# A change to a kernel

A Trainium2 kernel in raw Bass. Each change is traced through the code before it is run; then its result is given, and at the end why.

## The inputs

From the reference program:

~~~python
kernel_name = 'mk_xattn_ffn_d1_seqx_r8_1e18ba'
~~~

The reference program's inputs, by name, type and shape:

~~~text
x: float32 [4, 512, 128]
ctx_768: float32 [4, 77, 96]
L0_xattn_Wq: float32 [128, 128]
L0_xattn_bq: float32 [128]
L0_xattn_Wkv: float32 [256, 96]
L0_xattn_bkv: float32 [256]
L0_xattn_Wo: float32 [128, 128]
L0_xattn_bo: float32 [128]
L0_ffn_gate_w: float32 [8, 128]
L0_ffn_wg: float32 [8, 512, 128]
L0_ffn_wu: float32 [8, 512, 128]
L0_ffn_wd: float32 [8, 128, 512]
~~~

## The kernel

This version passes the check below. Parts that the changes do not touch are left out, as marked.

~~~python
from contextlib import ExitStack
import concourse.bass as bass
from concourse import mybir
ALU = mybir.AluOpType
ACT = mybir.ActivationFunctionType
F32 = mybir.dt.float32
F32R = mybir.dt.float32r
BF16 = mybir.dt.bfloat16
U32 = mybir.dt.uint32
X = mybir.AxisListType.X
P = 128
B, L, D = 4, 512, 128
LT = L // P
NT = B * LT
M, C = 77, 96
H, DH = 16, 8
G = 4
QD = H // G
E, I, TOPK = 8, 512, 2
IC = I // P
EPS = 1e-5
SCALE = float(DH) ** -0.5
ROW_HI, ROW_LO, ROW_KLO, ROW_MAX = 0, 8, 16, 24
PARTS = 3
AT_MAX, ROWS = 96, 104
SPAN = B * L + P
TILES = B * L * TOPK // P + E - 1
DUMMY = TILES - B * L * TOPK // P
ROWW = D + 2
RET = B * L * TOPK
LAST = TILES - 1
BEFORE = 5
STAGED = 4
WARM = 24
FILL = {("X", 0): 4, ("P", 0): 8, ("R", 0, 0, 0): 15, ("R", 0, 0, 2): 4, ("R", 0, 0, 3): 2, ("R", 0, 1, 0): 1,
        ("R", 0, 1, 1): 2, ("T", 0, 0): 5, ("R", 0, 2, 2): 2, ("R", 0, 3, 0): 9, ("O", 0, 1): 2, ("R", 2, 0, 3): 3,
        ("X", 3): 1, ("R", 3, 0, 1): 2, ("O", 1, 1): 4, ("R", 3, 0, 3): 1, ("Y", 2): 5, ("A", 3): 2}
PHASE_AT = (0, 8, 16, TILES)
PHASE_BATCHES = (2, 3, 4)
for _n in range(2):
    assert (PHASE_BATCHES[_n] * L * TOPK - E * (P - 1)) // P >= PHASE_AT[_n + 1]
AHEAD = (PHASE_BATCHES[1] * L * TOPK + E * (P - 1)) // P
PHASE_MAX = max(b - a for a, b in zip(PHASE_AT, PHASE_AT[1:]))
EULER = 2.718281828459045
YR = 4
PLAN = """
M:0 CV:0 XL:1 R1:0 NV:0 M:1 KP:0 R1:1 XL:2 QC:0 N:1 X:0 P:0 KP:1 KP:2 VP:0 KP:3 KB:0 KB:1 KB:2 KL:1,0 Q:0,0 R:0,0,0
R:0,0,1 R:0,0,2 Q:0,1 KL:1,3 Q:0,2 Q:0,3 R:0,0,3 R:0,1,0 R:0,1,1 R:0,1,2 R:0,1,3 R:0,2,0 WD:0 KL:1,1 CP:0 X:1 CC:0
T:0,0 R:0,2,1 R:0,2,2 R:0,2,3 VC:0 KL:3,3 QC:1 KV:2,0 KL:2,3 KB:3 P:1 KL:1,2 Q:1,0 Q:1,1 Q:1,2 R:0,3,0 R:0,3,1 R:0,3,2
R:0,3,3
S:0,0
S:0,1 T:0,1
# ... lines 53 to 104 left out
def xattn_moe(nc, x, ctxT, wq, bq, stack, wk, wv, wo, bo, gateT, wgu, wd, low, out):
    xg = nc.dram_tensor("xg", (E * SPAN + DUMMY * P, ROWW), F32, kind="Internal").ap()
    yr = nc.dram_tensor("yr", (RET + P, D), F32, kind="Internal").ap()
    with ExitStack() as ctx:
        def sb(name, shape, dt=F32):
            return ctx.enter_context(nc.sbuf_tensor(name, shape, dt))
        def sem(name):
            return ctx.enter_context(nc.semaphore(name))
# ... lines 113 to 126 left out
        KS, KS_AT = QD * (B - 1) * G * M, E * 2 * 2 * I - QD * (B - 1) * G * M
        wd_s = sb("wd_s", [P, E, IC * D])
        ident = sb("ident", [P, P])
        before = sb("before", [P, P], BF16)
# ... lines 131 to 143 left out
        qparts = sb("qparts", [P, PARTS, L], F32R)
        qhi, qlo, qhi_twin = qparts[:, 0], qparts[:, 1], qparts[:, 2]
        Q_AT = 4
# ... lines 147 to 150 left out
        def keys(b):
            return ks[:, :, b] if b < B - 1 else ks_last[:]
# ... lines 153 to 156 left out
        ER = 4
# ... lines 158 to 160 left out
        an = sb("an", [P, LT, 2, 2 * G, DH])
        anT = sb("anT", [D, L])
        x2_even = sb("x2_even", [P, 2, LT, D])
        x2 = [x2_even[:, 0], xb[:, 1], x2_even[:, 1], xb[:, 3]]
# ... lines 165 to 170 left out
        yb = xs[:].rearrange("p t k w -> p (t k w)")[:, 0:NT * TOPK * D].rearrange("p (t k d) -> p t k d", k=TOPK, d=D)
# ... lines 172 to 186 left out
        base = sb("base", [P, E])
# ... lines 188 to 208 left out
        pad_at = sb("pad_at", [1, E], U32)
        padrow = sb("padrow", [P, ROWW])
        warm = sb("warm", [P, 1])
        xt = xb[:, 0].rearrange("p t d -> p (t d)")[:, 0:2 * ROWW].rearrange("p (n w) -> p n w", n=2)
        ysb = sb("ysb", [P, YR, D])
        ehi, elo = qs[1][:, 0, 0:2 * P].rearrange("p (n m) -> p n m", n=2), qs[1][:, 1, 0:2 * P].rearrange("p (n m) -> p n m", n=2)
        meta = sb("meta", [P, TILES, 2])
        sg, hid, hT = qt, osb, xnT
        ridx = sb("ridx", [P, YR], U32)
        work = [ctx.enter_context(nc.psum_tensor(f"work{n}", [P, 512], F32)) for n in range(3)]
        opv = ctx.enter_context(nc.psum_tensor("opv", [P, 512], F32))
        st = ctx.enter_context(nc.psum_tensor("st", [P, G, 512], F32))
        s_x = [sem(f"s_xin{b}") for b in range(B)]
        s_wk = sem("s_wk"); s_wkr = sem("s_wkr"); s_wq = sem("s_wq"); s_wvo = sem("s_wvo"); s_wv = sem("s_wv"); s_wgu = [sem(f"s_wgu{e}") for e in range(E)]; s_wd = sem("s_wd")
        s_id = sem("s_id"); s_cst = sem("s_cst"); s_pool = sem("s_pool")
        s_dve = sem("s_dve")
        s_stat1 = sem("s_stat1"); s_rstd1 = sem("s_rstd1"); s_xn = [sem(f"s_xn{b}") for b in range(B)]; s_xb = [sem(f"s_xb{b}") for b in range(B)]
        s_kps = sem("s_kps"); s_kr = sem("s_kr"); s_ksr = sem("s_ksr"); s_mask = sem("s_mask")
        s_ks = sem("s_ks")
# ... lines 228 to 238 left out
        s_disp = [sem(f"s_disp{b}") for b in range(B)]; s_out = sem("s_out")
        s_warm = sem("s_warm"); s_pad = sem("s_pad"); s_padw = sem("s_padw"); s_tab = sem("s_tab")
        s_ld = [sem(f"s_ld{n}") for n in range(2)]
        s_meta = sem("s_meta")
        s_t = sem("s_t"); s_eT = sem("s_eT"); s_elo = sem("s_elo"); s_whi = [sem(f"s_whi{e}") for e in range(E)]; s_wlo = [sem(f"s_wlo{e}") for e in range(E)]; s_gate = sem("s_gate"); s_up = sem("s_up")
        s_silu = sem("s_silu"); s_hid = sem("s_hid"); s_h = sem("s_h"); s_hT = sem("s_hT")
        s_d = sem("s_d"); s_y = sem("s_y")
        s_ret = [sem(f"s_ret{n}") for n in range(YR)]
        s_ks3 = [sem(f"s_ks3_{b}") for b in range(B)]; s_vpz = sem("s_vpz"); s_one = sem("s_one"); s_padz = sem("s_padz"); s_end = sem("s_end"); s_second = [sem(f"s_second{b}") for b in range(B)]
        s_yb = [sem(f"s_yb{n}") for n in range(B + 1)]
        s_fin = sem("s_fin")
        PAIRS = H // 2
        last = B - 1
        HALVES = (slice(0, LT // 2), slice(LT // 2, LT))
        steps = [(kind,) + tuple(int(n) for n in at.split(",")) for kind, at in (word.split(":") for word in PLAN.split())]
        tail = set(steps[steps.index(("L", -1)):])
        reader = {"X": (s_xnT, lambda b: b + 1), "P": (s_qlo, lambda b: b + 1),
                  "R": (s_mx, lambda b, i, lt: NT * b + LT * i + lt + 1), "T": (s_nm, lambda b, hf=0: b + 2 if b else hf + 1),
                  "O": (s_an, lambda b, h: 2 * b + h + 1), "A": (s_anT, lambda b: b + 1),
# ... lines 258 to 261 left out
        for n, s in enumerate(uses):
            bank[s] = 2 if s in tail else n % 3
            earlier[s] = held[bank[s]]
            held[bank[s]] = s
        def read_out(eng, s):
            if s:
                who, value = reader[s[0]]
                eng.wait_ge(who, value(*s[1:]))
        free = [[s for s in uses if bank[s] == n][-1] for n in range(2)]
        def claim(eng, s):
            read_out(eng, earlier[s])
            return work[bank[s]]
        FIRST, STOP, UNROLL = PHASE_AT[2] + 2, LAST - 4, 4
        assert (STOP - FIRST) % UNROLL == 0 and UNROLL % YR == 0
        def pipeline(eng, step):
            with eng.Fori(0, (STOP - FIRST) // UNROLL) as i:
                for c in range(UNROLL):
                    step(UNROLL * i + FIRST + c, FIRST + c)
            for t in range(STOP, LAST + 3):
                step(t, t)
        def down_bank(c):
            return work[0] if c == LAST + 1 else work[1]
        def store(eng, n, b, part=slice(0, LT)):
            eng.wait_ge(s_fin, 2 * n + 2)
            eng.dma_start(out[b].rearrange("(p t) d -> p t d", p=P)[:, part], x2[b][:, part]).then_inc(s_out, 16)
        def at_least(eng, s, value):
            if not isinstance(value, int) or value > 0:
                eng.wait_ge(s, value)
        block = ctx.enter_context(nc.Block())
        @block.sync
        def _(sp):
            def load_x(b):
                sp.dma_start(xb[:, b], x[b].rearrange("(p t) d -> p t d", p=P)).then_inc(s_x[b], 16)
            def load_wgu(e):
                sp.dma_start(wgu_s[:, e % STAGED, :], wgu[e]).then_inc(s_wgu[e], 16)
# ... lines 297 to 299 left out
            for s in steps:
# ... lines 301 to 306 left out
                        sp.wait_ge(s_wlo[b - STAGED], 1)
                    load_wgu(b)
                elif kind == "WD":
                    for e in range(2 * b, 2 * b + 2):
                        sp.dma_start(wd_s[:, e, :], wd[e]).then_inc(s_wd, 16)
                elif kind == "PD":
                    sp.wait_ge(s_pad, 1)
                    sp.dma_start(xg[E * SPAN:E * SPAN + P * DUMMY, :].rearrange("(n p) w -> p n w", p=P),
                                 padrow[:, None, :].to_broadcast([P, DUMMY, ROWW])).then_inc(s_padw, 16)
                elif kind == "Q":
                    i = s[2]
                    sp.wait_ge(s_qlo, b + 1)
                    sp.wait_ge(s_qtwin, b + 1)
                    if b >= 2:
                        sp.wait_ge(s_s, PAIRS * (b - 2) + 2 * i + 2)
                    sp.dma_start(qs[b % 2][0:AT_MAX, i, :].bitcast(F32), qparts[G * DH * i:G * DH * i + G * DH].bitcast(F32)).then_inc(s_qs[i], 16)
                elif kind == "T" and b == 0:
                    hf = s[2]
                    sp.wait_ge(s_nm, hf + 1)
# ... lines 326 to 333 left out
            blocks = xg.rearrange("(n p) w -> n p w", p=P)
            def load(t, c):
                blk = sp.value_load(tile_block[0:1, bass.ds(t, 1)], min_val=0, max_val=E * SPAN // P + DUMMY - 1)
                at_least(sp, s_t, t - 1)
                at_least(sp, s_meta, t - 1)
                sp.dma_start(xt[:, c % 2, :],
                             blocks[bass.ds(blk, 1)].rearrange("a p w -> (a p) w")).then_inc(s_ld[c % 2], 16)
            def pads(first, count):
                sp.wait_ge(s_end, 1)
                for e in range(first, first + count):
                    at = sp.value_load(pad_at[0:1, e:e + 1], min_val=e * SPAN, max_val=e * SPAN + B * L)
                    sp.dma_start(xg[bass.ds(at, P), :], padrow[:]).then_inc(s_padw, 16)
            for t in range(FIRST):
                if t == PHASE_AT[0]:
                    sp.wait_ge(s_tab, 1)
                    sp.wait_ge(s_x2, 1)
                    for b in range(PHASE_BATCHES[0]):
                        sp.wait_ge(s_disp[b], 16 * LT * TOPK)
                elif t == PHASE_AT[1]:
                    sp.wait_ge(s_tab, 2)
                    sp.wait_ge(s_disp[2], 16 * LT * TOPK)
                elif PHASE_AT[2] - 4 <= t < PHASE_AT[2]:
                    pads(2 * (t - PHASE_AT[2] + 4), 2)
                elif t == PHASE_AT[2]:
                    sp.wait_ge(s_tab, 3)
                    sp.wait_ge(s_disp[3], 16 * LT * TOPK)
                    sp.wait_ge(s_padw, 16 * (E + 1))
                load(t, t)
            with sp.Fori(FIRST // 2, (TILES - 1) // 2) as i:
                for c in range(2):
                    load(2 * i + c, FIRST + c)
            load(LAST, LAST)
            def returned(tiles):
                for n in range(YR):
                    sp.wait_ge(s_ret[n], 16 * ((tiles + YR - 1 - n) // YR))
            def load_y(b, part=slice(0, LT)):
                to = slice(LT * b + part.start, LT * b + part.stop)
                sp.dma_start(yb[:, to].rearrange("p t k d -> p t (k d)"),
                             yr[TOPK * L * b:TOPK * L * (b + 1), :].rearrange("(p t k) d -> p t (k d)", p=P, k=TOPK)[:, part]).then_inc(s_yb[b + part.start // 2], 16)
            returned(AHEAD)
            for b in range(B - 1):
                load_y(b)
            returned(TILES)
            for part in HALVES:
                load_y(B - 1, part)
            for n, part in enumerate(HALVES):
                store(sp, B - 1 + n, B - 1, part)
            sp.wait_ge(s_out, 16 * (B + 1))
        @block.gpsimd
        def _(pool):
            pool.memset(ident[:], 0.0).then_inc(s_pool, 1)
            pool.memset(before[:], 1.0).then_inc(s_pool, 1)
            pool.wait_ge(s_pool, 1)
            pool.affine_select(out=ident[:], in_=ident[:], compare_op=ALU.not_equal, fill=1.0, base=0,
                               pattern=[[-1, P]], channel_multiplier=1).then_inc(s_id, 1)
            pool.memset(negpow[:], -0.5).then_inc(s_pool, 1)
            def rstd_1(b):
                pool.wait_ge(s_stat1, b + 1)
                pool.wait_ge(s_pool, 3)
                pool.tensor_tensor(rstd1[:, b], ve1[:, b], negpow[:], ALU.pow).then_inc(s_rstd1, 1)
            def rstd_2(b):
                pool.wait_ge(s_stat2, b + 1)
                if b:
                    pool.wait_ge(s_xs, b)
                pool.tensor_tensor(rstd2[:], ve2[:], negpow[:], ALU.pow).then_inc(s_rstd2, 1)
            def values_one():
                pool.memset(vp[:], 0.0).then_inc(s_vpz, 1)
                pool.wait_ge(s_vpz, 1)
                for j in range(2):
                    pool.memset(vp[:, :, :, j, :, 16 * j + DH:16 * j + DH + 1], 1.0).then_inc(s_one, 1)
            def pad_rows():
                pool.memset(padrow[:], 0.0).then_inc(s_padz, 1)
                pool.wait_ge(s_padz, 1)
                pool.iota(padrow[:, D + 1:D + 2], [[0, 1]], base=RET, channel_multiplier=1,
                          allow_small_or_imprecise_dtypes=True).then_inc(s_pad, 1)
            def constants():
                pool.wait_ge(s_pool, 2)
                pool.affine_select(out=before[:], in_=before[:], compare_op=ALU.is_gt, fill=0.0, base=0,
                                   pattern=[[1, P]], channel_multiplier=-1).then_inc(s_cst, 1)
                pool.memset(ones[:], 1.0).then_inc(s_cst, 1)
                pool.iota(lane[:], [[1, E]], base=0, channel_multiplier=0,
                          allow_small_or_imprecise_dtypes=True).then_inc(s_cst, 1)
                pool.iota(head[:], [[SPAN, E]], base=0, channel_multiplier=0,
                          allow_small_or_imprecise_dtypes=True).then_inc(s_cst, 1)
                pool.iota(ret_row[:].rearrange("p (b t) k -> p b t k", b=B), [[TOPK * L, B], [TOPK, LT], [1, TOPK]], base=0, channel_multiplier=TOPK * LT,
                          allow_small_or_imprecise_dtypes=True).then_inc(s_cst, 1)
                pool.iota(base[:], [[SPAN, E]], base=0, channel_multiplier=0,
                          allow_small_or_imprecise_dtypes=True).then_inc(s_cst, 1)
                pool.iota(steps128[:], [[P, NT]], base=0, channel_multiplier=0,
                          allow_small_or_imprecise_dtypes=True).then_inc(s_cst, 1)
                pool.iota(tile_no[:], [[1, TILES]], base=0, channel_multiplier=0,
                          allow_small_or_imprecise_dtypes=True).then_inc(s_cst, 1)
                pool.memset(one16[:], 1.0).then_inc(s_cst, 1)
                pool.memset(used[:], 0.0).then_inc(s_cst, 1)
                pool.memset(starts[:, 2 * E:], float(E * (SPAN // P))).then_inc(s_cst, 1)
                pool.iota(spans[:, 0:2 * E].rearrange("a (n e) -> a n e", n=2), [[0, 2], [SPAN // P, E]], base=0, channel_multiplier=0,
                          allow_small_or_imprecise_dtypes=True).then_inc(s_cst, 1)
                pool.memset(taken[:], 0.0).then_inc(s_cst, 1)
                pool.memset(euler[:], EULER).then_inc(s_cst, 1)
            def second(b):
                tb = slice(LT * b, LT * b + LT)
                pool.wait_ge(s_xs, b + 1)
                pool.tensor_copy(xs[:, tb, 1, 0:D], xs[:, tb, 0, 0:D]).then_inc(s_second[b], 1)
            def dispatch(b, n):
                t, k = LT * b + n // TOPK, n % TOPK
                if n == 0:
                    pool.wait_ge(s_second[b], 1)
                    pool.wait_ge(s_prob, b + 1)
                    pool.wait_ge(s_row, b + 1)
                pool.indirect_dma_start(out=xg, out_offset=bass.IndirectOffsetOnAxis(ap=row[:, t, k:k + 1], axis=0),
                                        in_=xs[:, t, k, :], in_offset=None).then_inc(s_disp[b], 16)
            last_row = pool.to_reg(RET - 1)
            def step(t, c):
                if c >= 2:
                    slot = (c - 2) % YR
                    pool.wait_ge(s_y, t - 1)
                    pool.nop(nofuse=True)
                    pool.indirect_dma_start(out=yr, out_offset=bass.IndirectOffsetOnAxis(ap=ridx[:, slot:slot + 1], axis=0),
                                            in_=ysb[:, slot, :], in_offset=None,
                                            bounds_check=last_row, oob_is_err=False).then_inc(s_ret[slot], 16)
            for s in steps:
                kind = s[0]
                b = s[1]
# ... lines 457 to 473 left out
                elif kind == "XB":
                    pool.wait_ge(s_wvo, 16 * 3)
                    pool.wait_ge(s_xn[b], 1)
                    pool.tensor_tensor(xb[:, b], xb[:, b], bo_s[:, None, :].to_broadcast([P, LT, D]), ALU.add).then_inc(s_xb[b], 1)
                elif kind == "KL":
                    i = s[2]
                    pool.wait_ge(s_ksr, i + 1)
                    pool.wait_ge(s_mask, 2)
                    pool.tensor_tensor(keys(b)[0:ROWS, i], kr[0:ROWS, i, None, M * b:M * b + M].bitcast(F32).to_broadcast([ROWS, G, M]),
                                       mask[0:ROWS, :, None].to_broadcast([ROWS, G, M]), ALU.mult).then_inc(s_ks3[b], 1)
                elif kind == "LP":
                    pool.wait_ge(s_whi[b], 1)
# ... lines 486 to 490 left out
                elif kind == "GX":
                    pool.wait_ge(s_gap, b + 1)
                    pool.wait_ge(s_cst, 14)
                    pool.tensor_tensor(gexp[:], euler[:], gap[:], ALU.pow).then_inc(s_gexp, 1)
                elif kind == "D":
                    dispatch(b, s[2])
                elif kind == "L":
                    step(b, b)
            pipeline(pool, step)
        @block.tensor
        def _(pe):
            pe.wait_ge(s_id, 1)
            def fill(count, to=st[:, 3]):
                for n in range(count):
                    nc.tensor.transpose(to[:, 0:P], ident[:], ident[:])
            down_expert = [pe.alloc_register(f"down_expert{n}") for n in range(2)]
            expert = {}
            def step(t, c):
                if c == -1:
                    read_out(pe, free[0])
                elif c == 0:
                    pe.wait_ge(s_e, PAIRS * B)
                    pe.wait_ge(s_wd, 16 * E)
                    for e in range(E):
                        pe.wait_ge(s_wlo[e], 1)
                elif c == 1:
                    pe.wait_ge(s_osb, 2 * B)
                elif c == 2:
                    read_out(pe, free[1])
                if c in PHASE_AT[:-1]:
                    pe.wait_ge(s_tab, PHASE_AT.index(c) + 1)
                if 0 <= c <= LAST:
                    e = pe.value_load(tile_expert[0:1, bass.ds(t, 1)], min_val=0, max_val=E - 1)
                    expert[c] = e
                    pe.wait_ge(s_elo, t + 1)
                    for n, done in ((0, s_gate), (1, s_up)):
                        whi_e, wlo_e = (w[:, bass.ds(e, 1), I * n:I * n + I].rearrange("p a n -> p (a n)") for w in (whi, wlo))
                        nc.tensor.matmul(st[:, 2 * n + c % 2, :], ehi[:, c % 2, :], whi_e, start=True, stop=False)
                        nc.tensor.matmul(st[:, 2 * n + c % 2, :], ehi[:, c % 2, :], wlo_e, start=False, stop=False)
                        nc.tensor.matmul(st[:, 2 * n + c % 2, :], elo[:, c % 2, :], whi_e, start=False, stop=True).then_inc(done, 1)
                if c + 1 <= LAST:
                    pe.wait_ge(s_ld[(c + 1) % 2], 8 * (t + 1 - (c + 1) % 2) + 16)
                    nc.tensor.transpose(work[0][:, 0:P], xt[:, (c + 1) % 2, 0:D], ident[:]).then_inc(s_t, 1)
                if 1 <= c <= LAST + 1:
                    pe.wait_ge(s_hid, t)
                    at_least(pe, s_hT, t - 1)
                    for n in range(IC):
                        last = nc.tensor.transpose(opv[:, P * n:P * n + P], hid[:, (c + 1) % 2, P * n:P * n + P], ident[:])
                    last.then_inc(s_h, 1)
                if c >= 2:
                    if isinstance(t, int) and STOP <= c < STOP + 2:
                        down_e = pe.value_load(tile_expert[0:1, t - 2:t - 1], min_val=0, max_val=E - 1)
                    elif not isinstance(t, int) and c < FIRST + 2:
                        down_e = bass.RuntimeValue.of_register_unchecked(down_expert[c % 2], min_val=0, max_val=E - 1)
                    else:
                        down_e = expert[c - 2]
                    pe.wait_ge(s_hT, t - 1)
                    at_least(pe, s_y, t - 3 if c > LAST else t - 2)
                    for n in range(IC):
                        last = nc.tensor.matmul(down_bank(c)[:, 0:D], hT[:, c % 2, P * n:P * n + P],
                                                wd_s[:, bass.ds(down_e, 1), D * n:D * n + D].rearrange("p a n -> p (a n)"),
                                                start=(n == 0), stop=(n == IC - 1))
                    last.then_inc(s_d, 1)
                if c in (FIRST - 2, FIRST - 1, FIRST + UNROLL - 2, FIRST + UNROLL - 1):
                    pe.reg_mov(down_expert[c % 2], e)
            fill(WARM)
            for s in steps:
# ... lines 558 to 564 left out
                elif kind == "KP":
                    i = s[1]
                    pe.wait_ge(s_wkr, i + 1)
                    nc.tensor.matmul(st[0:AT_MAX, i, 0:B * M], wk_r[:, i].rearrange("c g d n -> c (g d n)"), ctxT_s[:], start=True, stop=True).then_inc(s_kps, 1)
                elif kind == "VP":
                    pe.wait_ge(s_wk, 16 * 4)
                    pe.wait_ge(s_wv, 16 * 2)
                    for n in range(B):
                        last = nc.tensor.matmul(opv[0:M, D * n:D * n + D], ctxT_s[:, M * n:M * n + M], wv_s[:], start=True, stop=True)
                    last.then_inc(s_vps, 1)
                elif kind == "X":
                    pe.wait_ge(s_xn[b], 1)
# ... lines 577 to 583 left out
                elif kind == "R":
# ... lines 585 to 590 left out
                    nc.tensor.matmul(w[:, 0:G * M], qs[b % 2][0:AT_MAX, i, P * lt:P * lt + P],
                                     keys(b)[0:AT_MAX, i].rearrange("p g m -> p (g m)"), start=True, stop=True).then_inc(s_l, 1)
                elif kind == "T":
                    pe.wait_ge(s_nmp, b + 2 if b else s[2] + 1)
                    rows = slice(0, 2 * H) if b else slice(H * s[2], H * s[2] + H)
                    for t in range(LT):
                        last = nc.tensor.transpose(w[0:rows.stop - rows.start, P * t:P * t + P],
                                                   nmp[:, b % 2, t].bitcast(F32).rearrange("p a h -> p (a h)")[:, rows], ident[:])
                    last.then_inc(s_nt, 1)
                elif kind == "S":
                    n = PAIRS * b + s[2]
# ... lines 602 to 608 left out
                    for g in range(2 * (n % 2), 2 * (n % 2) + 2):
                        last = nc.tensor.matmul(st[0:M, g, :], keys(b)[0:ROWS, i, g, :], qs[b % 2][0:ROWS, i, :], start=True, stop=True)
                    last.then_inc(s_s, 1)
                elif kind == "V":
                    i = s[2]
# ... lines 614 to 618 left out
                    for g in range(G):
                        last = nc.tensor.matmul(opv[32 * g:32 * g + 32, :], vp[:, b, i // 2, i % 2, g, :],
                                                ex[:, (2 * n + g // 2) % ER, g % 2, :], start=(i % 2 == 0), stop=(i % 2 == 1),
                                                tile_position=(0, 32 * g))
                    last.then_inc(s_pv, 1)
                elif kind == "O":
                    hf = s[2]
                    pe.wait_ge(s_osb, 2 * b + hf + 1)
                    for t in range(LT):
                        last = nc.tensor.transpose(w[:, P * t:P * t + P], osb[:, hf, P * t:P * t + P], ident[:])
                    last.then_inc(s_ot, 1)
                elif kind == "A":
                    pe.wait_ge(s_an, 2 * (b + 1))
                    for t in range(LT):
                        last = nc.tensor.transpose(w[:, P * t:P * t + P],
                                                   an[:, t].rearrange("p a b d -> p (a b d)"), ident[:])
                    last.then_inc(s_at, 1)
                elif kind == "W":
                    if b == 0:
                        pe.wait_ge(s_wvo, 16 * 3)
                    pe.wait_ge(s_anT, b + 1)
                    for t in range(LT):
                        last = nc.tensor.matmul(w[:, P * t:P * t + P], anT[:, P * t:P * t + P], wo_s[:], start=True, stop=True)
                    last.then_inc(s_wo, 1)
                elif kind == "Y":
                    pe.wait_ge(s_xs, b + 1)
                    for t in range(LT):
                        last = nc.tensor.transpose(w[:, P * t:P * t + P], xs[:, LT * b + t, 0, 0:D], ident[:])
                    last.then_inc(s_x2t, 1)
                elif kind == "G":
                    pe.wait_ge(s_x2T, b + 1)
                    for t in range(LT):
                        last = nc.tensor.matmul(w[:, E * t:E * t + E], x2T[:, P * t:P * t + P], gateT_s[:], start=True, stop=True)
                    last.then_inc(s_g, 1)
                elif kind == "K":
                    pe.wait_ge(s_chosen, b + 1)
                    pe.wait_ge(s_cst, 14)
                    nc.tensor.matmul(w[:, 0:LT * E], before[:], chosen[:].rearrange("p t e -> p (t e)"), start=True, stop=False)
                    for t in range(LT - 1):
                        nc.tensor.matmul(w[:, E * (t + 1):LT * E], ones[:],
                                         chosen[:, t:t + 1, :].to_broadcast([P, LT - 1 - t, E]),
                                         start=False, stop=(t == LT - 2))
                    for t in range(LT):
                        last = nc.tensor.matmul(w[:, LT * E:LT * E + E], ones[:], chosen[:, t, :],
                                                start=(t == 0), stop=(t == LT - 1))
                    last.then_inc(s_rk, 1)
            pipeline(pe, step)
        @block.scalar
        def _(act):
            def high_part(e):
                act.wait_ge(s_wgu[e], 16)
                if e == 0:
                    act.wait_ge(s_ks, QD)
                    for b in range(1, B):
                        act.wait_ge(s_ks3[b], QD)
                elif e == Q_AT or (e + 1) * 4 * I > KS_AT:
                    act.wait_ge(s_s, PAIRS * (B - 1))
                nc.scalar.copy(whi[:, e], wgu_s[:, e % STAGED]).then_inc(s_whi[e], 1)
            def step(t, c):
                if c == -1:
                    act.wait_ge(s_s, PAIRS * B)
                if 0 <= c <= LAST:
                    act.wait_ge(s_gate, t + 1)
                    at_least(act, s_hid, t - 1)
                    nc.scalar.activation(sg[:, c % 2, :], st[:, c % 2, :], ACT.Silu).then_inc(s_silu, 1)
                if c + 1 <= LAST:
                    act.wait_ge(s_t, t + 2)
                    at_least(act, s_up, t)
                    nc.scalar.copy(ehi[:, (c + 1) % 2, :], work[0][:, 0:P]).then_inc(s_eT, 1)
                if c == -1:
                    act.wait_ge(s_pad, 1)
                    nc.scalar.activation(warm[:], padrow[:, 0:1], ACT.Silu).then_inc(s_warm, 1)
                if 1 <= c <= LAST + 1:
                    act.wait_ge(s_h, t)
                    at_least(act, s_d, t - 2)
                    nc.scalar.copy(hT[:, (c + 1) % 2, :], opv[:]).then_inc(s_hT, 1)
# ... lines 695 to 705 left out
            for s in steps:
# ... lines 707 to 709 left out
                if kind == "KP":
                    i = s[1]
                    act.wait_ge(s_kps, i + 1)
                    nc.scalar.copy(kr[0:AT_MAX, i, :], st[0:AT_MAX, i, 0:B * M]).then_inc(s_kr, 1)
                elif kind == "VC":
                    act.wait_ge(s_vps, 1)
                    act.wait_ge(s_one, 2)
                    for hf in range(2):
                        for j in range(2):
                            last = nc.scalar.copy(vp[:, :, hf, j, :, 16 * j:16 * j + DH],
                                                  opv[0:M, :].rearrange("m (b q g d) -> m b q g d", b=B, q=QD, g=G)[:, :, 2 * hf + j])
                    last.then_inc(s_vp, 1)
                elif kind == "E":
                    high_part(b)
# ... lines 724 to 748 left out
                elif kind == "S":
                    n = PAIRS * b + s[2]
                    act.wait_ge(s_s, n + 1)
                    if n >= ER:
                        act.wait_ge(s_pv, (n - ER) // 2 + 1)
                    nc.scalar.activation(ex[:, n % ER], st[0:M, 2 * (n % 2):2 * (n % 2) + 2, :], ACT.Exp, scale=SCALE).then_inc(s_e, 1)
                elif kind == "V" and s[2] % 2 == 1:
                    hf = s[2] // 2
# ... lines 757 to 760 left out
                elif kind == "A":
                    act.wait_ge(s_at, b + 1)
                    if b:
                        act.wait_ge(s_wo, b)
                    nc.scalar.copy(anT[:], w[:]).then_inc(s_anT, 1)
                elif kind == "Y":
                    act.wait_ge(s_x2t, b + 1)
                    if b:
                        act.wait_ge(s_g, b)
                    nc.scalar.copy(x2T[:], w[:]).then_inc(s_x2T, 1)
                elif kind == "G" and b < B - 1:
                    act.wait_ge(s_gap, b + 1)
                    nc.scalar.activation(gexp[:], gap[:], ACT.Exp).then_inc(s_gexp, 1)
            pipeline(act, step)
            for b in range(B - 1):
                store(act, b, b)
        @block.vector
        def _(dve):
            chain = [0]
            def link(ins):
                chain[0] += 1
                ins.then_inc(s_dve, 1)
                dve.wait_ge(s_dve, chain[0])
            V = nc.vector
            def stats1(b):
                dve.wait_ge(s_x[b], 16)
                for t in range(LT):
                    ins = V.bn_stats(stat[:, t, :], xb[:, b, t, :])
                link(ins)
                for t in range(LT):
                    ins = V.bn_aggr(mv1[:, b, t, :], stat[:, t, :])
                link(ins)
                V.tensor_scalar(ve1[:, b], mv1[:, b, :, 1], EPS, None, ALU.add).then_inc(s_stat1, 1)
            def norm1(b):
                dve.wait_ge(s_stat1, b + 1)
                dve.wait_ge(s_rstd1, b + 1)
                for t in range(LT):
                    ins = V.tensor_scalar(xn[:, b, t, :], xb[:, b, t, :], mv1[:, b, t, 0:1], rstd1[:, b, t:t + 1],
                                          ALU.subtract, ALU.mult)
                ins.then_inc(s_xn[b], 1)
            def low_part(e):
                dve.wait_ge(s_whi[e], 1)
                V.tensor_tensor(wlo[:, e], wgu_s[:, e % STAGED], whi[:, e].bitcast(F32), ALU.subtract).then_inc(s_wlo[e], 1)
            def add_returned(b, part, n):
                dve.wait_ge(s_yb[n], 16)
                for k in range(TOPK):
                    V.tensor_tensor(x2[b][:, part], x2[b][:, part], yb[:, LT * b + part.start:LT * b + part.stop, k, :], ALU.add).then_inc(s_fin, 1)
                    dve.wait_ge(s_fin, 2 * n + k + 1)
            def step(t, c):
                if c + 1 <= LAST:
                    dve.wait_ge(s_eT, t + 2)
                    at_least(dve, s_up, t)
                    V.tensor_tensor(elo[:, (c + 1) % 2, :], work[0][:, 0:P], ehi[:, (c + 1) % 2, :].bitcast(F32), ALU.subtract).then_inc(s_elo, 1)
                if 0 <= c <= LAST:
                    dve.wait_ge(s_silu, t + 1)
                    dve.wait_ge(s_up, t + 1)
                    at_least(dve, s_h, t - 1)
                    V.tensor_tensor(hid[:, c % 2, :], st[:, 2 + c % 2, :], sg[:, c % 2, :], ALU.mult).then_inc(s_hid, 1)
                if c >= 2:
                    dve.wait_ge(s_d, t - 1)
                    slot = (c - 2) % YR
                    at_least(dve, s_ret[slot], 16 // YR * (t - 2 - slot))
                    dve.wait_ge(s_meta, t - 1)
                    V.tensor_copy(ridx[:, slot:slot + 1], meta[:, bass.ds(t - 2, 1), 1])
                    V.tensor_scalar(ysb[:, slot, :], down_bank(c)[:, 0:D], meta[:, bass.ds(t - 2, 1), 0], None, ALU.mult).then_inc(s_y, 1)
                if c + 1 <= LAST:
                    dve.wait_ge(s_ld[(c + 1) % 2], 8 * (t + 1 - (c + 1) % 2) + 16)
                    V.tensor_copy(meta[:, bass.ds(t + 1, 1), :].rearrange("p a w -> p (a w)"), xt[:, (c + 1) % 2, D:D + 2]).then_inc(s_meta, 1)
            def blocks_in(out, js, whole):
                sizes = steps128[:, 1:js + 1] if whole else steps128[:, 0:js]
                link(V.tensor_tensor(more[:, :, 0:js], count[:, :, None].to_broadcast([1, E, js]),
                                     sizes[:, None, :].to_broadcast([1, E, js]), ALU.is_ge if whole else ALU.is_gt))
                link(V.tensor_reduce(out, more[:, :, 0:js], X, ALU.add))
            def table(p):
                js = PHASE_BATCHES[p] * L // P
                link(V.tensor_tensor(count[:], head[0:1, :], base[0:1, :], ALU.subtract))
                if p < 2:
                    if p == 1:
# ... lines 839 to 854 left out
            def table_end(p):
# ... lines 856 to 871 left out
                V.tensor_scalar(tile_expert[:, first:first + n], expf[:, 0:n], float(E - 1), None, ALU.min)
                V.tensor_tensor(tile_block[:, first:first + n], blkf[:, 0:n], tile_no[:, 0:n], ALU.add).then_inc(s_tab, 1)
            V.memset(kr[AT_MAX:ROWS].rearrange("p n m -> p (n m)").bitcast(F32), 1.0).then_inc(s_mask, 1)
            dve.wait_ge(s_id, 1)
            V.tensor_reduce(low_row[0:AT_MAX], ident[0:AT_MAX, PARTS - 1:AT_MAX:PARTS], X, ALU.add, negate=True)
            V.tensor_reduce(mask[0:AT_MAX], ident[0:AT_MAX, 0:AT_MAX].rearrange("p (g r) -> p g r", g=G), X, ALU.add)
            link(V.tensor_reduce(mask[AT_MAX:ROWS], ident[AT_MAX:ROWS, AT_MAX:ROWS].rearrange("p (g n) -> p g n", g=G), X, ALU.add))
            V.nop(nofuse=True).then_inc(s_mask, 1)
            for s in steps:
                kind = s[0]
# ... lines 882 to 890 left out
                elif kind == "XV":
                    dve.wait_ge(s_wvo, 16 * 3)
                    dve.wait_ge(s_xn[b], 1)
                    V.tensor_tensor(xb[:, b], xb[:, b], bo_s[:, None, :].to_broadcast([P, LT, D]), ALU.add).then_inc(s_xb[b], 1)
                elif kind == "SV":
                    tb = slice(LT * b, LT * b + LT)
# ... lines 897 to 939 left out
                elif kind == "O":
                    hf = s[2]
                    dve.wait_ge(s_ot, 2 * b + hf + 1)
                    if b and hf == 0:
                        dve.wait_ge(s_at, b)
                    o = w[:].rearrange("p (t h c) -> p t h c", t=LT, h=2 * G)
                    link(V.reciprocal(rd[:, hf], o[:, :, :, DH]))
                    V.tensor_tensor(an[:, :, hf], o[:, :, :, 0:DH],
                                    rd[:, hf][:, :, :, None].to_broadcast([P, LT, 2 * G, DH]), ALU.mult).then_inc(s_an, 1)
                elif kind == "W":
                    dve.wait_ge(s_wo, b + 1)
                    dve.wait_ge(s_xb[b], 1)
                    V.tensor_tensor(x2[b], w[:].rearrange("p (t d) -> p t d", t=LT), xb[:, b], ALU.add).then_inc(s_x2, 1)
                elif kind == "M2":
                    dve.wait_ge(s_x2, b + 1)
# ... lines 955 to 960 left out
                    if b:
                        dve.wait_ge(s_rstd2, b)
                    V.tensor_scalar(ve2[:], mv2[:, :, 1], EPS, None, ALU.add).then_inc(s_stat2, 1)
                elif kind == "N2":
                    dve.wait_ge(s_rstd2, b + 1)
# ... lines 966 to 986 left out
                elif kind == "G2":
# ... lines 988 to 990 left out
                    link(ins)
                    V.tensor_tensor(chosen[:], pick[:, 0], pick[:, 1], ALU.add).then_inc(s_chosen, 1)
                elif kind == "G3":
                    dve.wait_ge(s_gexp, b + 1)
# ... lines 995 to 999 left out
                elif kind == "K":
                    dve.wait_ge(s_rk, b + 1)
                    link(V.tensor_tensor(pos[:], w[:, 0:LT * E].rearrange("p (t e) -> p t e", t=LT),
                                         head[:, None, :].to_broadcast([P, LT, E]), ALU.add))
                    V.tensor_tensor(head[:], head[:], w[:, LT * E:LT * E + E], ALU.add).then_inc(s_pos, 1)
                elif kind == "KE":
                    tb = slice(LT * b, LT * b + LT)
                    for k in range(TOPK):
                        ins = V.tensor_tensor(posk[:, k], pick[:, k], pos[:], ALU.mult)
                    link(ins)
                    for k in range(TOPK):
                        ins = V.tensor_reduce(rowf[:, k], posk[:, k], X, ALU.add)
                    link(ins)
                    V.tensor_copy(row[:, tb, :], rowf[:].rearrange("p k t -> p t k")).then_inc(s_row, 1)
                    if b == B - 1:
                        V.tensor_copy(pad_at[:], head[0:1, :]).then_inc(s_end, 1)
            pipeline(dve, step)
            for b in range(B - 1):
                add_returned(b, slice(0, LT), b)
            for n, part in enumerate(HALVES):
                add_returned(B - 1, part, B - 1 + n)
def _layout(inputs):
    import numpy as np
    f = np.float32
    x = np.ascontiguousarray(inputs["x"])
    c = np.asarray(inputs["ctx_768"])
    ctxT = np.ones((C + 1, B * M), f)
    ctxT[:C] = c.reshape(B * M, C).T
    Wq, bq = np.asarray(inputs["L0_xattn_Wq"]), np.asarray(inputs["L0_xattn_bq"])
    Wkv, bkv = np.asarray(inputs["L0_xattn_Wkv"]), np.asarray(inputs["L0_xattn_bkv"])
    stack = np.zeros((P, 2, QD, P), f)
    wk = np.zeros((C + 1, QD, P), f); wv = np.zeros((C + 1, D), f)
    for h in range(H):
        i, g = divmod(h, G)
        for first in (ROW_HI, ROW_LO, ROW_KLO):
            r = 32 * g + first
            stack[DH * h:DH * h + DH, int(first == ROW_LO), i, r:r + DH] = np.eye(DH, dtype=f)
            wk[:C, i, r:r + DH] = Wkv[2 * DH * h:2 * DH * h + DH].T
            wk[C, i, r:r + DH] = bkv[2 * DH * h:2 * DH * h + DH]
        wk[C, i, 32 * g + ROW_MAX:32 * g + ROW_MAX + 2] = 1.0
        wv[:C, DH * h:DH * h + DH] = Wkv[2 * DH * h + DH:2 * DH * h + 2 * DH].T
        wv[C, DH * h:DH * h + DH] = bkv[2 * DH * h + DH:2 * DH * h + 2 * DH]
    low = np.zeros((P, 1), f)
    for g in range(G):
        low[32 * g + ROW_KLO:32 * g + ROW_KLO + DH, 0] = -1.0
    Wo = np.asarray(inputs["L0_xattn_Wo"])
    wo = np.zeros((D, D), f)
    for hf in range(2):
        for g in range(G):
            for j in range(2):
                h = G * (2 * hf + j) + g
                r = 64 * hf + (2 * g + j) * DH
                wo[r:r + DH] = Wo[:, DH * h:DH * h + DH].T
    bo = np.ascontiguousarray(np.broadcast_to(np.asarray(inputs["L0_xattn_bo"]), (P, D)))
    gateT = np.ascontiguousarray(np.asarray(inputs["L0_ffn_gate_w"]).T)
    wg, wu, wd = (np.asarray(inputs["L0_ffn_" + n]) for n in ("wg", "wu", "wd"))
    wgu = np.ascontiguousarray(np.concatenate([wg.transpose(0, 2, 1), wu.transpose(0, 2, 1)], axis=2))
    wdT = np.ascontiguousarray(wd.transpose(0, 2, 1).reshape(E, IC, P, D).transpose(0, 2, 1, 3).reshape(E, P, IC * D))
    return dict(x=x, ctxT=ctxT, wq=np.ascontiguousarray(Wq.T), bq=np.ascontiguousarray(bq.reshape(D, 1)), stack=stack, wk=wk, wv=wv, wo=wo, bo=bo, gateT=gateT, wgu=wgu, wd=wdT, low=low)
def kernel(**inputs):
    import concourse.bacc as _bacc
    from concourse.bass_utils import run_bass_kernel_spmd as _run
    nc = _bacc.Bacc("TRN2", target_bir_lowering=False, num_devices=1)
    arrays = _layout(inputs)
    args = {n: nc.dram_tensor(n + "_dram", a.shape, F32, kind="ExternalInput").ap() for n, a in arrays.items()}
    out = nc.dram_tensor("out_dram", (B, L, D), F32, kind="ExternalOutput").ap()
    xattn_moe(nc, out=out, **args)
    r = _run(nc, [{n + "_dram": a for n, a in arrays.items()}], core_ids=[0])
    return r.results[0]["out_dram"]
~~~

## The check

Each version is built for the chip and then run in the instruction-level simulator with its race detector on. The run must end, and the outputs must be finite and agree with the reference within bounds. A version can fail by a data race, a semaphore race, a deadlock, NaN or inf, wrong values, a read of memory that it has not written, or a refusal by the build. The simulator fills memory that was never written with NaN and refuses most reads of bytes that still belong to an earlier tile.

## Change 1, to the kernel above

~~~diff
--- before.py
+++ after.py
@@ -39,7 +39,10 @@
 PHASE_BATCHES = (2, 3, 4)
 for _n in range(2):
     assert (PHASE_BATCHES[_n] * L * TOPK - E * (P - 1)) // P >= PHASE_AT[_n + 1]
+DIRECT = 3
+COMB = TILES - DIRECT
 AHEAD = (PHASE_BATCHES[1] * L * TOPK + E * (P - 1)) // P
+assert AHEAD < COMB - DIRECT and (COMB - PHASE_AT[2]) % 2 == 0
 PHASE_MAX = max(b - a for a, b in zip(PHASE_AT, PHASE_AT[1:]))
 EULER = 2.718281828459045
 YR = 4
@@ -215,6 +218,9 @@
         meta = sb("meta", [P, TILES, 2])
         sg, hid, hT = qt, osb, xnT
         ridx = sb("ridx", [P, YR], U32)
+        tok_of = an[:].rearrange("p t a b d -> p (t a b d)")
+        lower = sb("lower", [P, DIRECT])
+        sel = [qparts[:, n].bitcast(F32) for n in range(DIRECT)]
         work = [ctx.enter_context(nc.psum_tensor(f"work{n}", [P, 512], F32)) for n in range(3)]
         opv = ctx.enter_context(nc.psum_tensor("opv", [P, 512], F32))
         st = ctx.enter_context(nc.psum_tensor("st", [P, G, 512], F32))
@@ -245,7 +251,7 @@
         s_d = sem("s_d"); s_y = sem("s_y")
         s_ret = [sem(f"s_ret{n}") for n in range(YR)]
         s_ks3 = [sem(f"s_ks3_{b}") for b in range(B)]; s_vpz = sem("s_vpz"); s_one = sem("s_one"); s_padz = sem("s_padz"); s_end = sem("s_end"); s_second = [sem(f"s_second{b}") for b in range(B)]
-        s_yb = [sem(f"s_yb{n}") for n in range(B + 1)]
+        s_zero = sem("s_zero"); s_tok = sem("s_tok"); s_sel = sem("s_sel"); s_comb = sem("s_comb"); s_finp = sem("s_finp"); s_fin2 = sem("s_fin2"); s_yb = [sem(f"s_yb{n}") for n in range(B + 1)]
         s_fin = sem("s_fin")
         PAIRS = H // 2
         last = B - 1
@@ -281,8 +287,8 @@
                 step(t, t)
         def down_bank(c):
             return work[0] if c == LAST + 1 else work[1]
-        def store(eng, n, b, part=slice(0, LT)):
-            eng.wait_ge(s_fin, 2 * n + 2)
+        direct_bank = (work[2], st[:, 1], st[:, 3])
+        def store(eng, b, part=slice(0, LT)):
             eng.dma_start(out[b].rearrange("(p t) d -> p t d", p=P)[:, part], x2[b][:, part]).then_inc(s_out, 16)
         def at_least(eng, s, value):
             if not isinstance(value, int) or value > 0:
@@ -313,6 +319,8 @@
                     sp.wait_ge(s_pad, 1)
                     sp.dma_start(xg[E * SPAN:E * SPAN + P * DUMMY, :].rearrange("(n p) w -> p n w", p=P),
                                  padrow[:, None, :].to_broadcast([P, DUMMY, ROWW])).then_inc(s_padw, 16)
+                    sp.dma_start(yr[TOPK * L * (B - 1):RET, :].rearrange("(n p) d -> p n d", p=P),
+                                 padrow[:, None, 0:D].to_broadcast([P, TOPK * LT, D])).then_inc(s_zero, 16)
                 elif kind == "Q":
                     i = s[2]
                     sp.wait_ge(s_qlo, b + 1)
@@ -359,10 +367,9 @@
                     sp.wait_ge(s_disp[3], 16 * LT * TOPK)
                     sp.wait_ge(s_padw, 16 * (E + 1))
                 load(t, t)
-            with sp.Fori(FIRST // 2, (TILES - 1) // 2) as i:
+            with sp.Fori(FIRST // 2, COMB // 2) as i:
                 for c in range(2):
                     load(2 * i + c, FIRST + c)
-            load(LAST, LAST)
             def returned(tiles):
                 for n in range(YR):
                     sp.wait_ge(s_ret[n], 16 * ((tiles + YR - 1 - n) // YR))
@@ -373,11 +380,13 @@
             returned(AHEAD)
             for b in range(B - 1):
                 load_y(b)
-            returned(TILES)
+                load(COMB + b, COMB + b)
+            returned(COMB)
             for part in HALVES:
                 load_y(B - 1, part)
             for n, part in enumerate(HALVES):
-                store(sp, B - 1 + n, B - 1, part)
+                sp.wait_ge(s_fin, n + 1)
+                store(sp, B - 1, part)
             sp.wait_ge(s_out, 16 * (B + 1))
         @block.gpsimd
         def _(pool):
@@ -444,7 +453,13 @@
                                         in_=xs[:, t, k, :], in_offset=None).then_inc(s_disp[b], 16)
             last_row = pool.to_reg(RET - 1)
             def step(t, c):
-                if c >= 2:
+                if c == STOP:
+                    pool.wait_ge(s_at, B)
+                    pool.iota(tok_of.rearrange("p (t n) -> p t n", t=LT), [[TOPK, LT], [TOPK * LT, P]], base=TOPK * L * (B - 1), channel_multiplier=0,
+                              allow_small_or_imprecise_dtypes=True).then_inc(s_tok, 1)
+                if c == 2:
+                    pool.wait_ge(s_zero, 16)
+                if 2 <= c < COMB + 2:
                     slot = (c - 2) % YR
                     pool.wait_ge(s_y, t - 1)
                     pool.nop(nofuse=True)
@@ -497,6 +512,11 @@
                 elif kind == "L":
                     step(b, b)
             pipeline(pool, step)
+            for b in range(B - 2):
+                pool.wait_ge(s_yb[b], 16)
+                for k in range(TOPK):
+                    pool.tensor_tensor(x2[b], x2[b], yb[:, LT * b:LT * b + LT, k, :], ALU.add).then_inc(s_finp, 1)
+                    pool.wait_ge(s_finp, TOPK * b + k + 1)
         @block.tensor
         def _(pe):
             pe.wait_ge(s_id, 1)
@@ -663,6 +683,13 @@
                                                 start=(t == 0), stop=(t == LT - 1))
                     last.then_inc(s_rk, 1)
             pipeline(pe, step)
+            for n in range(DIRECT):
+                t = COMB + n
+                pe.wait_ge(s_y, t + 1)
+                pe.wait_ge(s_sel, n + 1)
+                for lt in range(LT):
+                    last = nc.tensor.matmul(direct_bank[n][:, D * lt:D * lt + D], sel[n][:, P * lt:P * lt + P], ysb[:, t % YR, :], start=True, stop=True)
+                last.then_inc(s_comb, 1)
         @block.scalar
         def _(act):
             def high_part(e):
@@ -772,8 +799,11 @@
                     act.wait_ge(s_gap, b + 1)
                     nc.scalar.activation(gexp[:], gap[:], ACT.Exp).then_inc(s_gexp, 1)
             pipeline(act, step)
-            for b in range(B - 1):
-                store(act, b, b)
+            act.wait_ge(s_fin2, TOPK)
+            store(act, B - 2)
+            for b in range(B - 2):
+                act.wait_ge(s_finp, TOPK * b + TOPK)
+                store(act, b)
         @block.vector
         def _(dve):
             chain = [0]
@@ -801,11 +831,19 @@
             def low_part(e):
                 dve.wait_ge(s_whi[e], 1)
                 V.tensor_tensor(wlo[:, e], wgu_s[:, e % STAGED], whi[:, e].bitcast(F32), ALU.subtract).then_inc(s_wlo[e], 1)
-            def add_returned(b, part, n):
+            def add_returned(b, part, n, k):
                 dve.wait_ge(s_yb[n], 16)
-                for k in range(TOPK):
-                    V.tensor_tensor(x2[b][:, part], x2[b][:, part], yb[:, LT * b + part.start:LT * b + part.stop, k, :], ALU.add).then_inc(s_fin, 1)
-                    dve.wait_ge(s_fin, 2 * n + k + 1)
+                return V.tensor_tensor(x2[b][:, part], x2[b][:, part], yb[:, LT * b + part.start:LT * b + part.stop, k, :], ALU.add)
+            def add_direct(n, part):
+                dve.wait_ge(s_comb, n + 1)
+                return V.tensor_tensor(x2[B - 1][:, part], direct_bank[n][:, D * part.start:D * part.stop].rearrange("p (t d) -> p t d", d=D),
+                                       x2[B - 1][:, part], ALU.add)
+            def select(t):
+                dve.wait_ge(s_meta, t + 1)
+                dve.wait_ge(s_tok, 1)
+                link(V.tensor_scalar(lower[:, t - COMB:t - COMB + 1], meta[:, t, 1:2], -1.0, None, ALU.add))
+                link(V.tensor_scalar(sel[t - COMB], tok_of, meta[:, t, 1:2], None, ALU.is_equal))
+                V.scalar_tensor_tensor(sel[t - COMB], tok_of, lower[:, t - COMB:t - COMB + 1], sel[t - COMB], ALU.is_equal, ALU.add).then_inc(s_sel, 1)
             def step(t, c):
                 if c + 1 <= LAST:
                     dve.wait_ge(s_eT, t + 2)
@@ -826,6 +864,10 @@
                 if c + 1 <= LAST:
                     dve.wait_ge(s_ld[(c + 1) % 2], 8 * (t + 1 - (c + 1) % 2) + 16)
                     V.tensor_copy(meta[:, bass.ds(t + 1, 1), :].rearrange("p a w -> p (a w)"), xt[:, (c + 1) % 2, D:D + 2]).then_inc(s_meta, 1)
+                if COMB <= c <= LAST:
+                    select(c)
+                if c == LAST + 1:
+                    add_returned(B - 2, slice(0, LT), B - 2, 0).then_inc(s_fin2, 1)
             def blocks_in(out, js, whole):
                 sizes = steps128[:, 1:js + 1] if whole else steps128[:, 0:js]
                 link(V.tensor_tensor(more[:, :, 0:js], count[:, :, None].to_broadcast([1, E, js]),
@@ -1014,10 +1056,14 @@
                     if b == B - 1:
                         V.tensor_copy(pad_at[:], head[0:1, :]).then_inc(s_end, 1)
             pipeline(dve, step)
-            for b in range(B - 1):
-                add_returned(b, slice(0, LT), b)
-            for n, part in enumerate(HALVES):
-                add_returned(B - 1, part, B - 1 + n)
+            dve.wait_ge(s_fin2, 1)
+            add_returned(B - 2, slice(0, LT), B - 2, 1).then_inc(s_fin2, 1)
+            for n in range(DIRECT - 1):
+                link(add_direct(n, slice(0, LT)))
+            for h, part in enumerate(HALVES):
+                for k in range(TOPK):
+                    link(add_returned(B - 1, part, B - 1 + h, k))
+                add_direct(DIRECT - 1, part).then_inc(s_fin, 1)
 def _layout(inputs):
     import numpy as np
     f = np.float32
~~~

### Trace

1. The diff, hunk by hunk.
 - Constants: DIRECT = 3, COMB = TILES - 3, and an assert.
 - New names: `tok_of` over `an`, tensor `lower` (12 bytes a partition), `sel` over the three parts of `qparts`.
 - Semaphores s_zero, s_tok, s_sel, s_comb, s_finp, s_fin2. `direct_bank` is work[2], st[:, 1], st[:, 3]; `store` loses its wait.
 - sync: a zero DMA into `yr`; the load loop ends at COMB; loads 36 to 38 move between the `load_y` calls; `returned(COMB)`; stores wait on s_fin.
 - gpsimd: an iota at c == STOP, an s_zero wait at c == 2, returns limited to c < COMB + 2, and adds for batches 0 and 1.
 - tensor: twelve closing matmuls. scalar: store order 2, 0, 1.
 - vector: `select`, `add_direct`, and the returned adds split up.

2. Constants. TILES = 32 + 7 = 39, LAST = 38, COMB = 36, FIRST = 18, STOP = 34. AHEAD = (3072 + 1016) // 128 = 31. The assert needs 31 < 33 and (36 - 16) % 2 == 0; both hold.

3. Loads. `Fori(9, 18)` covers tiles 18 to 35; the three later calls cover 36, 37 and 38. Can `returned(31)` before load 36 block? It asks s_ret for 8, 8, 8 and 7 returns, tiles 0 to 30. Tile 30 returns at pool c = 32, and the engines at c = 32 need loads only to 33. Load 38 waits for s_t and s_meta of 37, which come from c = 35 steps. No cycle appears.

4. `load_y` for batch 0 now starts before load 36, for batch 1 before load 37 and for batch 2 before load 38. `yb` lies over `xs`. The dispatches that read `xs` were all waited for on sync (s_disp[3] at t = 16), and the PE transposes of `xs` precede the pipeline. Which tiles hold batches 0 to 2 depends on `table`, partly left out; the bound of 31 is the one the earlier code already used for these loads.

5. Zero fill. `yr[3072:4096]` as p n d has n = 8, and the source broadcast is [P, TOPK * LT = 8, 128]. It follows the s_pad wait, so the memset and iota are finished. Could a scatter of batch 3 rows land before the zeros? Pool waits s_zero >= 16 at c == 2, before its first scatter. Could that wait hang? The sync step loop ends before any load, and no s_y comes without loads. The later read of batch 3 waits on s_ret from scatters issued after that wait, so the zeros are ordered before it too.

6. Returns. Pool c = 2 to 37 scatters tiles 0 to 35, nine per slot. `returned(36)` asks (39 - n) // 4 = 9 for every n, i.e. 144. DVE for tile 36 waits s_ret[0] >= 4 * 36 = 144; tile 37 slot 1 and tile 38 slot 2 also give 144. All are reachable. `ysb` slots 0, 1, 2 keep tiles 36, 37, 38 with no later writer.

7. Token table. The iota gives tok[t*128 + n] = 3072 + 2t + 8n. `ret_row` for batch 3 is 3072 + 8p + 2t + k. Equality with row or row - 1 therefore matches k = 0 or k = 1. Does a pad match? Pad rows are 4096 + p, row - 1 is at least 4095, and tok is at most 3072 + 6 + 1016 = 4094. None matches. With slots on partitions, sel.T @ ysb gives [token n, D] for each t, which agrees with "(p t) d" in x2.

8. Overwriting `an`. It has 4*2*8*8 = 512 floats, the same as 4 * 128. Its printed reader is the PE transpose of kind A, and `s_at >= B` covers the fourth. The DVE writes precede that through s_an. Pool c = 34 happens once, and DVE waits s_tok before its first read at c = 36. Nothing pool waits for before the iota needs DVE c = 36.

9. Overwriting `qparts`. Three parts of 512 floats match `sel`. Are the Q DMAs of batch 3 finished when DVE writes at c = 36? Scores read `qs` after those DMAs, and all softmax steps precede c = 0 through s_e >= 32. The chain from s_h and s_silu carries this to DVE. Aliases in unprinted lines cannot be judged.

10. `select` details. meta for tile t was copied at c = t - 1, bringing s_meta to t + 1, the value awaited. `lower` and the first `sel` write are both linked before `scalar_tensor_tensor` reads them, which matters because the Trainium skill says a same-engine dependency without a semaphore can read stale data. All SBUF operands start at partition 0. The in-place output matches its input element by element. s_sel reaches 1, 2, 3.

11. Closing matmuls. For n = 0, 1, 2 PE waits s_y >= 37, 38, 39 and s_sel >= 1, 2, 3. Operands are fp32 on both sides, [128, 128] by [128, 128], four outputs filling one 2 KiB bank. Each start clears the bank's bits, but nothing accumulates across the four, so the earlier data stays; the Trainium skill's PSUM page says bits and not data are cleared.

12. Banks. st[:, 1] and st[:, 3] were last used at c = 37: Silu reads st[:, 1], DVE reads st[:, 3]. s_y = 38 comes at DVE c = 39, after both. work[2] served the tail steps, whose readers on ACT and DVE precede the pipeline's later work; s_y >= 37 follows them. Down projections use work[0] at c = 39 and work[1] at c = 40, so DVE's final reads there do not meet these writes. `add_direct(n)` waits s_comb >= n + 1, and PE is then on another bank. It has one PSUM input only, which is legal.

13. Removed waits. The s_fin wait in `store` is replaced by callers: ACT waits s_fin2 >= 2, then s_finp >= 2 and 4; sync waits s_fin >= 1 and 2. Batch 2 gets its first add at c = 39, then a wait for s_fin2 >= 1, then the second. Can c = 39 stall on s_yb[2]? `load_y(2)` follows load 37, which needs only earlier steps. It closes.

14. Pool adds. x2[0] is in x2_even and x2[1] is xb[:, 1], while `xt` occupies part of xb[:, 0]; no overlap. The waits run 1, 2, 3, 4 between the adds. The operands are SBUF, as GPSIMD requires.

15. Batch 3 adds. Direct 0 and 1 are linked over the whole tile; each half then takes two linked returned adds and direct 2. The unlinked direct 2 of half one touches no bytes of half two. s_yb indices are 3 and 4, matching `load_y`. Stores total 3 + 2 = 5, so s_out reaches 80.

16. Weighing. No fault emerged from the printed lines. The riskiest new access is the reuse of `qparts` and `an` for the selection matrices, closed by `pool.wait_ge(s_at, B)` and the s_tok wait, with the score chain through s_e for `qparts`. What remains is hidden aliasing and tile order in `table`. The forecast is a pass.

Verdict before the run: it passes the check (chance of passing: 85 in 100).

### Result

The version passed the check. It also gave the right result on a Trainium2 chip.

## Why change 1 passed

A near version failed with a data race:

~~~text
RaceCondition: Single-core race (core 0)
WRITE(lower) without proper synchronization with prior op READ(lower) which is DVE instruction #555, but this WRITE is only synchronized with DVE instructions through #554.
Prior Instruction I-5691 : DVE TensorScalarPtr wait:S[s_dve]>=111 out=[dt.float32@qparts_set:[[1536, 128], [1, 512]]] in=[dt.float32@an_set:[[512, 128], [1, 512]], dt.float32@lower_set:[[1, 128], [1, 1]], dt.float32@qparts_set:[[1536, 128], [1, 512]]] op0=AluOpType.is_equal reverse0=False op1=AluOpType.add reverse1=False apply_transpose=False is_tensor_scalar_addr=False is_scalar_tensor_tensor=True is_tensor_tensor_scan=False negate_second_output=False  update:S[s_sel]++1
[cut]
~~~

From that version to this one:

~~~diff
--- before.py
+++ after.py
@@ -220,5 +220,5 @@
         ridx = sb("ridx", [P, YR], U32)
         tok_of = an[:].rearrange("p t a b d -> p (t a b d)")
-        lower = sb("lower", [P, 1])
+        lower = sb("lower", [P, DIRECT])
         sel = [qparts[:, n].bitcast(F32) for n in range(DIRECT)]
         work = [ctx.enter_context(nc.psum_tensor(f"work{n}", [P, 512], F32)) for n in range(3)]
@@ -842,7 +842,7 @@
                 dve.wait_ge(s_meta, t + 1)
                 dve.wait_ge(s_tok, 1)
-                link(V.tensor_scalar(lower[:], meta[:, t, 1:2], -1.0, None, ALU.add))
+                link(V.tensor_scalar(lower[:, t - COMB:t - COMB + 1], meta[:, t, 1:2], -1.0, None, ALU.add))
                 link(V.tensor_scalar(sel[t - COMB], tok_of, meta[:, t, 1:2], None, ALU.is_equal))
-                V.scalar_tensor_tensor(sel[t - COMB], tok_of, lower[:, 0:1], sel[t - COMB], ALU.is_equal, ALU.add).then_inc(s_sel, 1)
+                V.scalar_tensor_tensor(sel[t - COMB], tok_of, lower[:, t - COMB:t - COMB + 1], sel[t - COMB], ALU.is_equal, ALU.add).then_inc(s_sel, 1)
             def step(t, c):
                 if c + 1 <= LAST:
~~~

The easiest place to break was `select`, which runs for tiles 36, 37 and 38. Its last instruction, `V.scalar_tensor_tensor(...)`, reads `lower` and increments only `s_sel`. No DVE instruction waits on `s_sel`; only the tensor engine does. The next call writes `lower` again.

`lower = sb("lower", [P, DIRECT])` and the index `t - COMB:t - COMB + 1` give the calls columns 0, 1 and 2, so no later write touches a column still being read. `sel[t - COMB]` is separate per tile in the same way.

The near version had `[P, 1]` and wrote `lower[:]` in each call. Its message names WRITE(lower) against READ(lower) by DVE instruction #555. The prior instruction, I-5691, is a `TensorScalarPtr` with `is_scalar_tensor_tensor=True`, `in=` including `lower_set:[[1, 128], [1, 1]]`, and `S[s_sel]++1`. The write was synchronized only through #554. The prior op is thus the `scalar_tensor_tensor`. The write is likely the next tile's `link(V.tensor_scalar(lower[:], ...))`; the message does not print it.

The deciding rule comes from the message: a DVE overwrite needs a synchronized path from an earlier DVE read. Whether the near version would go wrong on a chip was not run.

The trace in hindsight. The forecast was right. Step 10 comes nearest: it shows that both writes are linked before the `scalar_tensor_tensor` reads them, but it never asks about the reverse order, the next tile's write of `lower` after that unlinked read. Step 1 noted only "12 bytes a partition", without the reason for three columns. Steps 12 and 16 named other risks, the banks and the reuse of `qparts` and `an`. Recounts agree: 31 < 33, nine returns per slot giving 144, pad rows less one from 4095 against a largest token of 4094, and `s_out` at 80. Steps 4 and 9 leaned on left-out lines (tile order in `table`, aliases); the pass settles them for the check, and the chip run gave a right result.

To carry over. When a helper called once per tile ends in a read whose semaphore its own engine never waits on, check that the next call's first write goes to other bytes, or that a wait orders that read before the write.
